# A change to a kernel

A Trainium2 kernel in raw Bass. Each change is traced through the code before it is run; then its result is given, and at the end why.

## The inputs

The reference program's inputs, by name, type and shape:

~~~text
x: float32 [3125, 256]
src: int32 [100000]
dst: int32 [100000]
edge_attr_64: float32 [100000, 64]
edge_weight: float32 [100000]
L0_gnn_w1: float32 [256, 256]
L0_gnn_gamma1: float32 [256]
L0_gnn_beta1: float32 [256]
L0_gnn_w2: float32 [256, 256]
L0_gnn_eps_weight: float32 [1]
L0_gnn_gamma_h: float32 [256]
L0_gnn_beta_h: float32 [256]
L0_mix_W_qkv: float32 [256, 384]
L0_mix_W_out: float32 [128, 256]
L0_mix_b_out: float32 [256]
L0_ffn_Wg: float32 [256, 8]
L0_ffn_bg: float32 [8]
L0_ffn_bias: float32 [8]
L0_ffn_W1: float32 [8, 256, 512]
L0_ffn_b1: float32 [8, 512]
L0_ffn_W2: float32 [8, 512, 256]
L0_ffn_b2: float32 [8, 256]
L1_gnn_Wq: float32 [256, 256]
L1_gnn_bq: float32 [256]
L1_gnn_Wk: float32 [256, 256]
L1_gnn_bk: float32 [256]
L1_gnn_Wv: float32 [256, 256]
L1_gnn_bv: float32 [256]
L1_gnn_We: float32 [64, 32]
L1_gnn_be: float32 [32]
L1_gnn_Wo: float32 [256, 256]
L1_gnn_bo: float32 [256]
L1_gnn_ln1_g: float32 [256]
L1_gnn_ln1_b: float32 [256]
L1_gnn_ln2_g: float32 [256]
L1_gnn_ln2_b: float32 [256]
L1_gnn_W1: float32 [256, 1024]
L1_gnn_b1: float32 [1024]
L1_gnn_W2: float32 [1024, 256]
L1_gnn_b2: float32 [256]
L1_gnn_alpha: float32 [1]
L1_gnn_beta: float32 [1]
L1_mix_Wq: float32 [256, 256]
L1_mix_bq: float32 [256]
L1_mix_Wk: float32 [256, 256]
L1_mix_bk: float32 [256]
L1_mix_Wv: float32 [256, 256]
L1_mix_bv: float32 [256]
L1_mix_Wo: float32 [256, 256]
L1_mix_bo: float32 [256]
L1_mix_W1: float32 [256, 1024]
L1_mix_b1: float32 [1024]
L1_mix_W2: float32 [1024, 256]
L1_mix_b2: float32 [256]
L1_mix_ln1_g: float32 [256]
L1_mix_ln1_b: float32 [256]
L1_mix_ln2_g: float32 [256]
L1_mix_ln2_b: float32 [256]
L1_ffn_Wr: float32 [256, 8]
L1_ffn_br: float32 [8]
L1_ffn_W1: float32 [8, 256, 512]
L1_ffn_b1: float32 [8, 512]
L1_ffn_W2: float32 [8, 512, 256]
L1_ffn_b2: float32 [8, 256]
L1_ffn_gamma: float32 [256]
L1_ffn_beta: float32 [256]
~~~

## The kernel

This version passes the check below. Parts that the changes do not touch are left out, as marked.

~~~python
from collections import namedtuple
from contextlib import ExitStack, contextmanager
import concourse.bass as bass
from concourse import mybir
F32 = mybir.dt.float32
I32 = mybir.dt.int32
U32 = mybir.dt.uint32
BF16 = mybir.dt.bfloat16
ACT = mybir.ActivationFunctionType
ALU = mybir.AluOpType
AX = mybir.AxisListType
N, D, E, ED = 3125, 256, 100000, 64
P = 128
NT = -(-N // P)
NP = NT * P
KB = D // P
SUBS = 2
# ... lines 18 to 20 left out
NI = 416
# ... lines 22 to 24 left out
WS = 16
WI = WS // SUBS
NW = NS // WS
PAD_DST = NP - 1
H, DH = 8, 32
# ... lines 30 to 33 left out
VW = DH + 1
KV = D + H * VW
# ... lines 36 to 39 left out
def hold(eng, sem, value, ticks):
    eng.wait_ge(sem, value)
    eng.sem_inc(ticks, 1)
# ... lines 43 to 54 left out
    sh.semaphores = 0
def stage_copy_edges(nc, sh, x, dst, src, ew):
    R, W = 125, E // 125
    with ExitStack() as ctx:
        def sb(name, shape, dt=F32):
            return ctx.enter_context(nc.sbuf_tensor(name, shape, dt))
        def sem(name):
            return ctx.enter_context(semaphore(nc, sh, name))
# ... lines 63 to 65 left out
        after = sb("after", [R, W], I32)
# ... lines 67 to 122 left out
def stage_sort(nc, sh, ef):
    J = EP // P
    BANKS = [(c, min(512, NP - c)) for c in range(0, NP, 512)]
    with ExitStack() as ctx:
        def sb(n, shape, dt=F32):
            return ctx.enter_context(nc.sbuf_tensor(f"sort_{n}", shape, dt))
        def sem(n):
            return ctx.enter_context(semaphore(nc, sh, f"sort_{n}"))
# ... lines 131 to 140 left out
        to = sb("to", [P, 1], I32)
# ... lines 142 to 145 left out
        bank = ctx.enter_context(nc.psum_tensor("sort_bank", [P, 7, 512], F32))
        turned = ctx.enter_context(nc.psum_tensor("sort_turned", [P, 512], F32))
        loaded = sem("loaded")
        made = sem("made")
# ... lines 150 to 163 left out
        with nc.Block() as block:
            @block.sync
            def _(sp):
                with sp.If(sp.value_load(sh.unsorted[0:1, 0:1], min_val=0, max_val=P) != 0):
# ... lines 168 to 170 left out
                    sp.sem_inc(column_out, 16)
                    with sp.Fori(0, J) as j:
# ... lines 173 to 176 left out
                        sp.dma_start(sh.ef_p[:, bass.ds(j * P, P)], column[:, :]).then_inc(column_out, 16)
                    sp.wait_ge(column_out, 16 * J + 16)
            @block.gpsimd
            def _(pool):
                with pool.If(pool.value_load(sh.unsorted[0:1, 0:1], min_val=0, max_val=P) != 0):
                    pool.iota(arrays[3][:, :], pattern=[[1, J]], base=0, channel_multiplier=J).then_inc(made, 1)
                    pool.iota(node_i[:, :], pattern=[[1, NP]], base=0, channel_multiplier=0).then_inc(made, 1)
                    pool.affine_select(out=earlier[:, :], in_=sh.ones[:, :], compare_op=ALU.is_gt, fill=0.0,
                                       base=0, pattern=[[1, P]], channel_multiplier=-1).then_inc(made, 1)
# ... lines 186 to 198 left out
            def _(pe):
                with pe.If(pe.value_load(sh.unsorted[0:1, 0:1], min_val=0, max_val=P) != 0):
# ... lines 201 to 204 left out
                    pe.wait_ge(made, 3)
# ... lines 206 to 211 left out
                    with pe.Fori(0, J) as j:
                        hold(pe, row_in, 16 * j + 16, pe_ticks)
                        pe.transpose(turned[0:ED, 0:P], row[:, :], sh.ident[:, :]).then_inc(turn_ready, 1)
            @block.vector
            def _(dve):
                with dve.If(dve.value_load(sh.unsorted[0:1, 0:1], min_val=0, max_val=P) != 0):
                    dve.memset(start[:, :], 0.0)
                    dve.wait_ge(loaded, 48)
                    dve.wait_ge(made, 3)
# ... lines 221 to 227 left out
                    dve.sem_inc(here_ready, 1)
# ... lines 229 to 236 left out
                    with dve.Fori(0, J) as j:
                        dve.tensor_scalar(here[:, :], node[:, :], dst_f[:, bass.ds(j, 1)], None, ALU.is_equal)
                        dve.drain()
                        dve.sem_inc(here_ready, 1)
# ... lines 241 to 243 left out
                        dve.sem_inc(here_ready, 1)
# ... lines 245 to 250 left out
                    dve.sem_inc(sent_out, 4)
                    with dve.Fori(0, J) as j:
# ... lines 253 to 257 left out
                        dve.sem_inc(send_ready, 1)
                    with dve.Fori(0, J) as j:
# ... lines 260 to 262 left out
                        dve.sem_inc(order_ready, 1)
# ... lines 264 to 266 left out
                        dve.sem_inc(column_ready, 1)
def stage_edge_tables(nc, sh):
    with ExitStack() as ctx:
        def sb(name, shape, dt=F32):
            return ctx.enter_context(nc.sbuf_tensor(name, shape, dt))
        def sem(name):
            return ctx.enter_context(semaphore(nc, sh, name))
# ... lines 274 to 281 left out
        tiles = sb("tiles", [P, 2, NCH])
        count = sb("count", [P, NCH])
        through = sb("through", [P, NCH])
        before = sb("before", [P, NCH])
# ... lines 286 to 308 left out
        bank = ctx.enter_context(nc.psum_tensor("bank", [P, 3, 512], F32))
        wide, turned = bank[:, 0:2, :], bank
# ... lines 311 to 322 left out
        ids_in = sem("ids_in")
# ... lines 324 to 330 left out
        with nc.Block() as block:
            @block.sync
            def _(sp):
                with nc.allow_non_contiguous_dma(reason="two words of each chunk"):
                    d = sh.dst_p.rearrange("(a c e) -> a c e", a=1, e=EC)
                    sp.dma_start(ends[:, 0, :], d[:, :, 0]).then_inc(ends_in, 16)
                    sp.dma_start(ends[:, 1, :], d[:, :, EC - 1]).then_inc(ends_in, 16)
                    sp.wait_ge(chunks_ready, 1)
# ... lines 339 to 345 stand in the diff
                    sp.dma_start(sh.xn_d[g * TU * P:(g + 1) * TU * P, :].rearrange("(t p) f -> p t f", p=P),
                                 sh.xn[:, g * TU:(g + 1) * TU, :]).then_inc(stored, 16)
                sp.wait_ge(goal_ready, 1)
                sp.dma_start(sh.goal_d.rearrange("(b p) e -> p b e", b=NBK), goal[0:HB, :, :]).then_inc(ids_in, 16)
                sp.wait_ge(key_ready, 1)
                sp.dma_start(sh.key_d.rearrange("(b p) e -> p b e", b=NBK), key[0:HB, :, :]).then_inc(ids_in, 16)
                sp.wait_ge(ids_in, 64)
                sp.wait_ge(stored, 16 * TG)
            @block.gpsimd
            def _(pool):
# ... lines 356 to 359 left out
                for b in range(NBK):
                    for to, of in ((dst_r[0:HB, b, :], sh.dst_p), (src_r[0:HB, b, :], sh.src_p),
                                   (rows[0:HB, 2, b, :], sh.ew_p)):
                        pool.indirect_dma_start(to, None, of.rearrange("(c e) -> c e", e=EC),
# ... lines 364 to 366 left out
            def _(pe):
# ... lines 368 to 371 left out
                for t in range(NT):
# ... lines 373 to 375 left out
                    for k in range(KB):
                        last = pe.transpose(norm_turned[:, t % TU, k * P:(k + 1) * P], sh.xn[:, t, k * P:(k + 1) * P],
                                            sh.ident[:, :])
                    last.then_inc(norm_turn_ready, 1)
                pe.wait_ge(rows_ready, 1)
                for a in range(3):
                    for b in range(NBK):
# ... lines 383 to 385 left out
                        for k in range(SUBS):
# ... lines 387 to 401 left out
            def _(dve):
# ... lines 403 to 479 left out
                for a, to in enumerate((sh.lane_of, sh.src_of, sh.weight_of)):
                    for n in range(2):
                        dve.wait_ge(turned_ready, 2 * a + n + 1)
                        dve.tensor_copy(to[:, n * 2 * HB * SUBS:(n + 1) * 2 * HB * SUBS]
                                        .rearrange("p (b i k) -> p b k i", b=2, k=SUBS),
                                        turned[:, (2 * a + n) % 3, 0:2 * HB * SUBS]
                                        .rearrange("p (b k i) -> p b k i", b=2, k=SUBS)).then_inc(turned_kept, 1)
def stage_norm(nc, sh, name, load=None, table=None, turn=True, source=None, to=None, gain=None, shift=None,
               table_stored=None):
    with ExitStack() as ctx:
        def sb(n, shape, dt=F32):
            return ctx.enter_context(nc.sbuf_tensor(f"{name}_{n}", shape, dt))
        def sem(n):
            return ctx.enter_context(semaphore(nc, sh, f"{name}_{n}"))
# ... lines 494 to 498 left out
        turned = ctx.enter_context(nc.psum_tensor(f"{name}_turned", [P, TU, 512], F32))
# ... lines 500 to 508 left out
        with nc.Block() as block:
            @block.sync
            def _(sp):
# ... lines 512 to 519 left out
                if table is not None:
                    for g in range(TG):
                        sp.wait_ge(rows_ready, TU * (g + 1))
                        sp.dma_start(table[g * TU * P:(g + 1) * TU * P, :].rearrange("(t p) f -> p t f", p=P),
                                     to[:, g * TU:(g + 1) * TU, :]).then_inc(table_stored, 16)
            @block.vector
            def _(dve):
# ... lines 527 to 529 left out
                if source is None:
                    dve.sem_inc(rows_ready, NT)
# ... lines 532 to 548 left out
            def _(act):
# ... lines 550 to 552 left out
                if turn:
                    if gain is not None:
                        act.wait_ge(affine_in, 32)
                    act.sem_inc(turn_used, TU)
                    with act.Fori(0, TG) as g:
                        for u in range(TU):
                            hold(act, turn_ready, TU * g + (u + 1), act_ticks)
                            if gain is None:
                                act.activation(sh.xt[:, :, bass.ds((TU * g + u) * P, P)],
                                               turned[:, u, 0:KB * P].rearrange("p (k n) -> p k n", k=KB),
                                               ACT.Copy).then_inc(turn_used, 1)
# ... lines 564 to 578 left out
def stage_aggregate(nc, sh, ef_t, we, be, wk, wv, wq_t, w_out, b_out, eps_w, gnn0_loads):
    HD = P
    UI = 2 * WI
    NB = UI * SUBS
# ... lines 583 to 585 left out
    W = D + 1
    WE = WS * P // 2
    BIG = 1.0e30
    with ExitStack() as ctx:
        def sb(n, shape, dt=F32):
            return ctx.enter_context(nc.sbuf_tensor(f"agg_{n}", shape, dt))
        def sem(n):
            return ctx.enter_context(semaphore(nc, sh, f"agg_{n}"))
        rows = sb("rows", [P, NB, W])
        member = sb("member", [P, NB // 2, P])
# ... lines 596 to 623 left out
        sums = ctx.enter_context(nc.psum_tensor("agg_sums", [P, 4, 512], F32))
# ... lines 625 to 632 left out
        added = sem("added")
# ... lines 634 to 664 left out
        with nc.Block() as block:
            @block.sync
            def _(sp):
# ... lines 668 to 671 left out
                def feats_load(n, p):
                    with sp.If(unsorted == 0):
                        sp.dma_start(feats[0:ED, p, :], ef_t[:, bass.ds(n * WE, WE)]).then_inc(feats_in[p], 16)
                    with sp.If(unsorted != 0):
                        sp.dma_start(feats[0:ED, p, :], sh.ef_p[:, bass.ds(n * WE, WE)]).then_inc(feats_in[p], 16)
# ... lines 677 to 683 left out
                for to, of in gnn0_loads:
                    sp.dma_start(to, of).then_inc(sh.gnn0_in, 16)
# ... lines 686 to 696 left out
                def ep_store(n, p):
                    sp.wait_ge(ep_ready, 2 * n + 2)
                    sp.dma_start(sh.ep_d[bass.ds(n * WI, WI)].rearrange("c p f -> p c f"),
                                 ep[:, p, :].rearrange("p (c f) -> p c f", c=WI)).then_inc(ep_out[p], 16)
# ... lines 701 to 727 left out
            def _(act):
# ... lines 729 to 744 left out
                act.sem_inc(ep_out[0], 16)
                act.sem_inc(ep_out[1], 16)
                items(0, KEYS_AT)
                for g, (c, w) in enumerate(COLS):
                    act.wait_ge(keys_ready, g + 1)
                    act.activation(kt[:, c:c + w], keys[:, g % 2, 0:w], ACT.Copy).then_inc(keys_kept, 1)
# ... lines 751 to 754 left out
                for t in range(NT):
# ... lines 756 to 758 left out
                    act.activation(ke[:, t % 2, :], turned[:, t % 2, 0:P], ACT.Copy).then_inc(turn_kept, 1)
# ... lines 760 to 770 left out
            def _(dve):
# ... lines 772 to 775 left out
                def add_sums(b):
                    _, tiles = nc.values_load_multi_w_load_instructions(
                        sh.tile_id[0:1, BI * b:BI * (b + 1)], engines=(mybir.EngineType.DVE,), min_val=0, max_val=NT - 1)
                    for n, t in enumerate(tiles):
                        dve.wait_ge(summed, WI + BI * b + n + 1)
                        a = sh.acc_rows[:, bass.ds(t, 1), 0:W].rearrange("p a w -> p (a w)")
                        dve.tensor_tensor(a, a, sums[:, n, 0:W], ALU.add).then_inc(added, 1)
# ... lines 783 to 801 left out
                dve.sem_inc(added, 4)
# ... lines 803 to 863 left out
            def _(pe):
# ... lines 865 to 873 left out
                def sum_items(b):
                    for j in range(BI * b, BI * (b + 1)):
                        pe.wait_ge(added, j + 1)
# ... lines 877 to 887 left out
                pe.sem_inc(summed, WI)
# ... lines 889 to 901 left out
                pe.wait_ge(added, 4 + UI * ZSUM_AT)
                def turn(t):
                    if t >= 2:
                        pe.wait_ge(turn_kept, t - 1)
                    pe.transpose(turned[:, t % 2, 0:P], kt[:, t * P:(t + 1) * P], sh.ident[:, :]).then_inc(turn_ready, 1)
# ... lines 907 to 943 left out
def stage_gnn0(nc, sh):
    NG = len(COLS)
    with ExitStack() as ctx:
        def sb(n, shape, dt=F32):
            return ctx.enter_context(nc.sbuf_tensor(f"gnn0_{n}", shape, dt))
        def ps(n, shape, dt=F32):
            return ctx.enter_context(nc.psum_tensor(f"gnn0_{n}", shape, dt))
        def sem(n):
            return ctx.enter_context(semaphore(nc, sh, f"gnn0_{n}"))
# ... lines 953 to 967 left out
        bank = ps("bank", [P, 4, 512])
# ... lines 969 to 1118 left out
FB = F1 // P
GT = 4
# ... lines 1121 to 1124 left out
        def sb(n, shape, dt=F32):
            return ctx.enter_context(nc.sbuf_tensor(f"gate_{n}", shape, dt))
        def sem(n):
            return ctx.enter_context(semaphore(nc, sh, f"gate_{n}"))
# ... lines 1129 to 1189 left out
GS = 256
EX = 8
# ... lines 1192 to 1195 left out
def stage_moe(nc, sh, w1_of, w2_of, b1_of, b2_of, function):
    A = GS // P
    with ExitStack() as ctx:
        def sb(n, shape, dt=F32):
            return ctx.enter_context(nc.sbuf_tensor(f"moe_{n}", shape, dt))
        def ps(n, shape, dt=F32):
            return ctx.enter_context(nc.psum_tensor(f"moe_{n}", shape, dt))
        def sem(n):
            return ctx.enter_context(semaphore(nc, sh, f"moe_{n}"))
        earlier = sb("earlier", [P, P])
        chosen = sb("chosen", [P, NT, EX])
        through = sb("through", [P, EX, NT])
        total = sb("total", [P, EX])
        before = sb("before", [P, EX])
# ... lines 1210 to 1213 left out
        at = sb("at", [P, NT, EX])
# ... lines 1215 to 1242 left out
        hidden = sb("hidden", [P, FB, GS])
# ... lines 1244 to 1247 left out
        bank, inverse = turned[:, 0], turned[:, 1]
        made = sem("made")
# ... lines 1250 to 1267 left out
        with nc.Block() as block:
# ... lines 1269 to 1281 left out
            def _(pool):
                pool.affine_select(out=earlier[:, :], in_=sh.ones[:, :], compare_op=ALU.is_gt, fill=0.0,
                                   base=0, pattern=[[1, P]], channel_multiplier=-1).then_inc(made, 1)
                pool.iota(pair_i[:, :, :], pattern=[[2 * P, NT], [1, 2]], base=1, channel_multiplier=2).then_inc(made, 1)
                pool.iota(spare_i[:, :], pattern=[[P, HI]], base=SPARE + 1, channel_multiplier=1).then_inc(made, 1)
# ... lines 1287 to 1308 left out
            def _(pe):
# ... lines 1310 to 1333 left out
                pe.wait_ge(made, 1)
                pe.wait_ge(total_ready, 1)
                pe.matmul(bank[:, 0:EX], earlier[:, :], total[:, :], start=True, stop=True)
                pe.matmul(bank[:, EX:2 * EX], sh.ones[:, :], total[:, :], start=True, stop=True).then_inc(summed, 1)
# ... lines 1338 to 1344 left out
                pe.sem_inc(turn_ready, 2)
                pe.sem_inc(down_ready, 2)
# ... lines 1347 to 1361 left out
            def _(act):
                def keep(q):
                    act.activation(cols[:, q, :, :].rearrange("p k n -> p (k n)"), turned[:, q, :], ACT.Copy
                                   ).then_inc(cols_ready, 1)
# ... lines 1366 to 1372 left out
                act.sem_inc(cols_ready, 1)
# ... lines 1374 to 1386 left out
            def _(dve):
# ... lines 1388 to 1394 left out
                dve.wait_ge(made, 3)
# ... lines 1396 to 1457 left out
                dve.sem_inc(y_ready, 2)
                dve.sem_inc(y_free, 2)
# ... lines 1460 to 1466 left out
def stage_ffg(nc, sh, w1_of, w2_of, b1_of, mix_gain):
    with ExitStack() as ctx:
        def sb(n, shape, dt=F32):
            return ctx.enter_context(nc.sbuf_tensor(f"ffg_{n}", shape, dt))
        def sem(n):
            return ctx.enter_context(semaphore(nc, sh, f"ffg_{n}"))
# ... lines 1473 to 1476 left out
        hidden = sb("hidden", [P, FB, GT * P])
# ... lines 1478 to 1499 left out
        with nc.Block() as block:
# ... lines 1501 to 1540 left out
            def _(act):
# ... lines 1542 to 1545 left out
                def keep(g):
                    act.wait_ge(turn_ready, g + 1)
                    c = g * GT * P
                    w = min(GROUPS[g][1] * P, N - c)
                    for k in range(KB):
                        last = act.activation(sh.xt[:, k, c:c + w], up[:, k, 0:w], ACT.Copy,
                                              accum_out=sh.col_sums[:, k, g:g + 1])
                        if w < GROUPS[g][1] * P:
                            last = act.activation(sh.xt[:, k, c + w:NP], up[:, k, w:NP - c], ACT.Copy)
                    last.then_inc(turn_kept, 1)
# ... lines 1556 to 1625 left out
def stage_ffx(nc, sh, w1_of, w2_of, b1_of, gamma, beta, out):
    with ExitStack() as ctx:
        def sb(n, shape, dt=F32):
            return ctx.enter_context(nc.sbuf_tensor(f"ffx_{n}", shape, dt))
        def sem(n):
            return ctx.enter_context(semaphore(nc, sh, f"ffx_{n}"))
# ... lines 1632 to 1635 left out
        hidden = sb("hidden", [P, FB, GT * P])
# ... lines 1637 to 1652 left out
        added = sem("added")
        stored = sem("stored")
        with nc.Block() as block:
            @block.sync
            def _(sp):
# ... lines 1658 to 1663 left out
                for g, tiles in GROUPS:
                    sp.wait_ge(added, g + 1)
# ... lines 1666 to 1718 left out
            def _(dve):
# ... lines 1720 to 1726 left out
                def finish(g):
# ... lines 1728 to 1740 left out
                    dve.tensor_tensor(sh.x[:, a, :], sh.x[:, a, :], sh.work[:, a, :], ALU.add).then_inc(added, 1)
# ... lines 1742 to 1767 left out
def stage_mid(nc, sh, w, bq, bk, bv, g5, s5, wk, wq, wv, wo, mbq, mbk, mbv, bo, g3, s3, gain3, shift3, b2):
    NG = len(COLS)
    NB = NG * KB
    YB, RB, TB, KVB, PB = 10, 8, 4, 4, 3
    LEAD = 2
    with ExitStack() as ctx:
        def sb(n, shape, dt=F32):
            return ctx.enter_context(nc.sbuf_tensor(f"mid_{n}", shape, dt))
        def ps(n, shape, dt=F32):
            return ctx.enter_context(nc.psum_tensor(f"mid_{n}", shape, dt))
        def sem(n):
            return ctx.enter_context(semaphore(nc, sh, f"mid_{n}"))
# ... lines 1780 to 1809 left out
        values = kv[:, :, D:KV].rearrange("p q (h v) -> p q h v", h=H)
# ... lines 1811 to 1817 left out
        bank = out[:, :, :, :].rearrange("p a b c -> p (a b) c")
# ... lines 1819 to 1869 left out
        with nc.Block() as block:
# ... lines 1871 to 1908 left out
            def _(pe):
# ... lines 1910 to 1920 left out
                def collect(t):
                    pe.wait_ge(phi_k_ready, t + 1)
                    rows = min(P, N - t * P)
                    for k in range(KB):
                        pe.matmul(zsum[:, k, 0:D], kr[0:rows, t % PB, k * P:(k + 1) * P], sh.xn[0:rows, t, :],
                                  start=(t == 0), stop=False, skip_group_check=True)
                        last = pe.matmul(zsum[:, k, D:D + 1], kr[0:rows, t % PB, k * P:(k + 1) * P], sh.ones[0:rows, 0:1],
                                         start=False, stop=(t == NT - 1), skip_group_check=True)
                    last.then_inc(zsummed, 1)
# ... lines 1930 to 2363 left out
def stage_flash(nc, sh, w1, w2, b1):
    G = WS // 4
    W = H * VW
    LO, HI_ = slice(0, D), slice(D, KV)
    BIG = 1.0e30
    with ExitStack() as ctx:
        def sb(n, shape, dt=F32):
            return ctx.enter_context(nc.sbuf_tensor(f"flash_{n}", shape, dt))
        def ps(n, shape, dt=F32):
            return ctx.enter_context(nc.psum_tensor(f"flash_{n}", shape, dt))
        def sem(n):
            return ctx.enter_context(semaphore(nc, sh, f"flash_{n}"))
        ring = sh.store[:, 0:2 * WS * KV].rearrange("p (s c) -> p s c", c=KV)
# ... lines 2377 to 2380 left out
        hidden = sb("hidden", [P, FB, P])
        goal = sb("goal", [P, 2, WS * P], BF16)
        mem_t = sb("mem_t", [P, 2, 512])
        member = sb("member", [P, 2, 4, P])
# ... lines 2385 to 2394 left out
        own_i = sb("own_i", [P, WS], I32)
        row_j = sb("row_j", [P, 1])
        row_i = sb("row_i", [P, 2], I32)
# ... lines 2398 to 2403 left out
        back = sb("back", [H, WS + 1])
        carry = sb("carry", [H, 2, WS])
        fall = sb("fall", [H, 1])
# ... lines 2407 to 2412 stand in the diff
        up = ps("up", [P, 512])
        down = ps("down", [P, 512])
        st, ends, carried, pt = small[:, 0:P], small[0:H, P:P + 2 * WS], small[:, 160:160 + 2 * WS], small[:, 192:192 + P + H]
# ... lines 2416 to 2443 left out
        sums_done = sem("sums_done")
        rescaled = sem("rescaled")
        added = sem("added")
        up_ready = sem("up_ready")
# ... lines 2448 to 2458 stand in the diff
            body(Window(0, 0, 1), None, None)
            for i in range(0, NT):
                body(Window(2 * i + 1, 1, i + 1), Window(2 * i, 0, i + 1), (i, 0))
# ... lines 2462 to 2464 left out
        with nc.Block() as block:
            @block.sync
            def _(sp):
# ... lines 2468 to 2471 left out
                def load(w, p, first=False):
                    if not first:
                        sp.wait_ge(off_ready, G * w - G)
                    sp.dma_start(goal[:, p, :], sh.goal_d[bass.ds(WI * w, WI), :].rearrange("(a i) e -> a (i e)", a=1)
# ... lines 2476 to 2478 left out
                    for n in range(WI):
                        c = sp.value_load(sh.chunk_id[0:1, bass.ds(WI * w + n, 1)], min_val=0, max_val=NCH - 1)
                        sp.dma_start(ep[:, p, n * SUBS:(n + 1) * SUBS, :].rearrange("p k d -> p (k d)"),
                                     sh.ep_d[bass.ds(c, 1)].rearrange("c p f -> p (c f)")).then_inc(ep_in[p], 16)
                    if not first:
                        sp.wait_ge(p_ready, w - 1)
                    lines = sh.flags_d[bass.ds(WS * w, WS)].rearrange("j n e -> j (n e)")
# ... lines 2486 to 2488 left out
                    sp.dma_start(steps[:, p, :], sh.steps_d[bass.ds(w, 1), :].to_broadcast([H, 4 * WS + 1])
# ... lines 2490 to 2493 left out
                for i in range(1, NT):
# ... lines 2495 to 2497 left out
                    sp.dma_start(xt_s[:, :, :], sh.xt_d[bass.ds(i, 1)].rearrange("t p k n -> p (t k) n")).then_inc(xt_in, 16)
                load(NW - 2, 0)
                load(NW - 1, 1)
                sp.wait_ge(sums_done, 2 * WI + WI * (NW - 1))
                sp.dma_start(sh.x[:, :, :], sh.x_d).then_inc(sh.x_back, 16)
                sp.wait_ge(sums_done, 2 * WI + WI * NW)
                sp.dma_start(sh.xn[:, :, :], sh.xn2_d).then_inc(sh.xn_back, 16)
            @block.gpsimd
            def _(pool):
                pool.iota(own_i[:, :], pattern=[[1, WS]], base=0, channel_multiplier=0).then_inc(iotas, 1)
                pool.iota(row_i[:, 0:1], pattern=[[1, 1]], base=0, channel_multiplier=1).then_inc(iotas, 1)
                def gather(w, p):
                    for g in range(G):
                        hold(pool, sums_done, WI * w + (2 * g + 2), pool_ticks)
                        for k in range(4):
                            s = p * WS + 4 * g + k
                            c = WS * w + 4 * g + k
                            pool.indirect_dma_start(ring[:, s, :], None, sh.kv_d,
# ... lines 2516 to 2521 left out
            def _(pe):
                pe.sem_inc(sums_done, 2 * WI)
                pe.sem_inc(down_ready, 1)
                pe.wait_ge(heads_ready, 1)
                pe.transpose(small[0:H, 0:P], row_head[:, :], sh.ident[:, :]).then_inc(heads_ready, 1)
                pe.wait_ge(heads_kept, 1)
                def ask(s, g, tiles):
                    pe.wait_ge(mem_t_ready, G * s.at + (g + 1))
                    if not (isinstance(s.at, int) and s.at == 0 and g == 0):
                        pe.wait_ge(mult_done, G * s.at + g)
                    for n in range(2):
                        t = tiles[2 * g + n]
                        for k in range(SUBS):
                            c = n * SUBS + k
# ... lines 2536 to 2557 stand in the diff
                        pe.wait_ge(exp_ready, a.at + 1)
                        pe.transpose(st, scaled[:, :], sh.ident[:, :]).then_inc(st_ready, 1)
                    if ffn is not None:
                        i, half = ffn
# ... lines 2562 to 2570 left out
                    if s is not None:
                        ask_tiles = tile_numbers(pe, s)
                    if a is not None:
                        pe.wait_ge(z_ready, a.at + 1)
# ... lines 2575 to 2578 left out
                    if a is not None:
                        pe.wait_ge(chain_ready, a.at + 1)
                        pe.matmul(carried, head_row[:, :], carry[:, :, :].rearrange("h a j -> h (a j)"),
                                  start=True, stop=True).then_inc(carry_ready, 1)
                    if ffn is not None:
                        pe.wait_ge(hidden_ready, 2 * i + (half + 2))
                        pe.wait_ge(down_added, i + 1)
                        for m in range(FB):
                            last = pe.matmul(down[:, 0:D], hidden[:, m, :], w2_s[:, half * FB + m, :],
                                             start=(half == 0 and m == 0), stop=(half == 1 and m == FB - 1))
                        last.then_inc(down_ready, 1)
                    if a is not None:
                        pe.wait_ge(p_ready, a.at + 1)
                        pe.transpose(pt[:, 0:P], low[:, :], sh.ident[:, :])
                        pe.matmul(pt[:, P:P + H], first_hot[:, :], diag[:, :], start=True, stop=True).then_inc(back_ready, 1)
# ... lines 2594 to 2622 stand in the diff
                act.sem_inc(hidden_ready, 1)
                act.sem_inc(exp_ready, 1)
                act.wait_ge(heads_ready, 2)
                act.activation(head_row[:, :], small[0:H, 0:P], ACT.Copy).then_inc(heads_kept, 1)
                def place(s, g):
                    n = G * s.at + g
                    if g == 0:
                        act.wait_ge(goal_in[s.side], 16 * s.turn)
                    if not (isinstance(n, int) and n < 2):
                        act.wait_ge(query_ready, n - 1)
                    act.activation(mem_t[:, g % 2, :], goal[:, s.side, g * 512:(g + 1) * 512], ACT.Abs,
# ... lines 2634 to 2637 left out
                def belong(a, g):
                    hold(act, sums_done, WI * a.at + (2 * g + 2 * WI - 2), act_ticks)
                    for k in range(4):
                        act.activation(member[:, g % 2, k, :], sh.lane[:, :], ACT.Abs, scale=-1.0,
                                       bias=sh.lane_of[:, bass.ds(WS * a.at + (4 * g + k), 1)])
                    act.drain()
# ... lines 2644 to 2653 stand in the diff
                        place(s, 0)
                    if s is not None:
                        place(s, 1)
                    if ffn is not None:
# ... lines 2658 to 2660 left out
                        act.wait_ge(down_ready, 2 * i + (half + 1))
                        for m in range(FB):
                            last = act.activation(hidden[:, m, :], up[:, m * P:(m + 1) * P], ACT.Relu,
                                                  bias=b1_s[:, half * FB + m:half * FB + m + 1])
# ... lines 2665 to 2697 stand in the diff
                dve.wait_ge(iotas, 2)
                dve.tensor_scalar(row_i[:, 1:2], row_i[:, 0:1], WS - 1, None, ALU.bitwise_and)
                dve.tensor_scalar(row_i[:, 0:1], row_i[:, 0:1], WS.bit_length() - 1, None, ALU.arith_shift_right)
# ... lines 2701 to 2704 left out
                dve.drain()
                dve.tensor_scalar(bar[:, :], own[:, :], row_j[:, 0:1], -4.0 * BIG, ALU.not_equal, ALU.mult)
                dve.tensor_scalar(row_head[:, :], own[:, 0:H], sides[:, 0:1], None, ALU.is_equal)
# ... lines 2708 to 2713 stand in the diff
                    dve.wait_ge(gathered[s.side][g], 64 * s.turn)
                    if g == 0:
                        dve.wait_ge(ep_in[s.side], 16 * WI * s.turn)
                    r = key_rows(s, g).rearrange("p k (h d) -> p k h d", h=H)
                    dve.tensor_tensor(r, r, ep[:, s.side, 4 * g:4 * g + 4, :].unsqueeze(2).to_broadcast([P, 4, H, DH]), ALU.add
                                      ).then_inc(add_done, 1)
                def mult(s, g):
                    dve.wait_ge(add_done, G * s.at + (g + 1))
                    dve.wait_ge(query_ready, G * s.at + (g + 1))
                    r = key_rows(s, g)
                    dve.tensor_tensor(r, r, query[:, :].rearrange("p (k f) -> p k f", k=4), ALU.mult).then_inc(mult_done, 1)
                def reduce(s, g):
                    dve.wait_ge(mult_done, G * s.at + (g + 1))
# ... lines 2727 to 2729 left out
                def scale(s):
                    dve.wait_ge(reduce_done, G * s.at + G)
                    dve.scalar_tensor_tensor(
                        out=scaled[:, :].rearrange("p (h j) -> p j h", h=H),
                        in0=dots[:, :].rearrange("p (j h) -> p j h", h=H), scalar=float(DH) ** -0.5,
                        in1=sh.weight_of[:, bass.ds(WS * s.at, WS)].unsqueeze(2).to_broadcast([P, WS, H]),
                        op0=ALU.mult, op1=ALU.mult).then_inc(scaled_ready, 1)
                def within(a):
                    dve.wait_ge(flags_in[a.side], 16 * (H + 1) * a.turn)
                    dve.wait_ge(st_ready, a.at + 1)
                    dve.tensor_tensor_scan(ahead[:, :], flags[:, a.side, 0, :], st, -BIG, ALU.add, ALU.max)
                    dve.drain()
                    dve.tensor_tensor_scan(top[:, ::-1], flags[:, a.side, 1, ::-1], ahead[:, ::-1], -BIG, ALU.add, ALU.max)
# ... lines 2743 to 2745 left out
                def across(a):
                    dve.wait_ge(ends_ready, a.at + 1)
                    dve.tensor_tensor_scan(run[:, 1:WS + 1], steps[:, a.side, WS:2 * WS], ends[:, 0:WS], run[:, 0:1],
                                           ALU.add, ALU.max)
                    dve.tensor_tensor_scan(back[:, WS - 1::-1], steps[:, a.side, 4 * WS - 1:3 * WS - 1:-1],
                                           ends[:, 2 * WS - 1:WS - 1:-1], -BIG, ALU.add, ALU.max)
                    dve.tensor_scalar(first_hot[:, :], sh.lane[0:H, :], steps[:, a.side, 4 * WS:4 * WS + 1], None, ALU.is_equal)
                    dve.drain()
                    dve.tensor_tensor(carry[:, 0, :], steps[:, a.side, 0:WS], run[:, 0:WS], ALU.add)
                    dve.tensor_tensor(carry[:, 1, :], steps[:, a.side, 2 * WS:3 * WS], back[:, 1:WS + 1], ALU.add)
                    dve.tensor_scalar(fall[:, :], run[:, 0:1], back[:, 0:1], 0.0, ALU.subtract, ALU.min)
                    dve.drain().then_inc(chain_ready, 1)
                    dve.tensor_scalar(diag[:, :], sh.ident[0:H, 0:H], fall[:, 0:1], None, ALU.mult)
                    dve.tensor_copy(run[:, 0:1], run[:, WS:WS + 1])
                def lower(a):
                    dve.wait_ge(carry_ready, a.at + 1)
# ... lines 2762 to 2765 left out
                    dve.drain()
                    for n in range(2):
                        dve.scalar_tensor_tensor(out=top[:, :], in0=flags[:, a.side, 2 + n, :], scalar=sides[:, n:n + 1],
# ... lines 2769 to 2778 stand in the diff
                    e = pa[:, 0:P].rearrange("p (h j) -> p j h", h=H)[:, 4 * g:4 * g + 4, :]
                    dve.tensor_tensor(r, r, e.unsqueeze(3).to_broadcast([P, 4, H, VW]), ALU.mult).then_inc(pv_ready, 1)
                def body(s, a, ffn):
                    if s is not None:
                        add(s, 0)
                    if a is not None:
                        within(a)
                        across(a)
                    if s is not None:
                        add(s, 1)
                    if a is not None:
                        lower(a)
# ... lines 2791 to 2798 stand in the diff
                        mult(s, 1)
                        add(s, 2)
                    if a is not None:
# ... lines 2802 to 2814 left out
                    if ffn is not None and ffn[1] == 1:
                        i = ffn[0]
                        dve.wait_ge(down_ready, 2 * i + 3)
                        w = sh.work[:, bass.ds(i, 1), :].rearrange("p a f -> p (a f)")
                        dve.tensor_tensor(w, w, down[:, 0:D], ALU.add).then_inc(down_added, 1)
                windows(dve, body)
def stage_attention_out(nc, sh, wo, bo, alpha, beta, b2, mix_shift):
    with ExitStack() as ctx:
        def sb(n, shape, dt=F32):
            return ctx.enter_context(nc.sbuf_tensor(f"ao_{n}", shape, dt))
        def sem(n):
            return ctx.enter_context(semaphore(nc, sh, f"ao_{n}"))
# ... lines 2827 to 2832 left out
        at = sb("at", [P, 2, KB, P])
        out = sb("out", [P, 2, D])
        turned = ctx.enter_context(nc.psum_tensor("ao_turned", [P, 2, 512], F32))
# ... lines 2836 to 2916 left out
def stage_route(nc, sh, wr, br, b2):
    X8 = 8
    CAPACITY = float(-(-N * 5 // (4 * X8)))
    with ExitStack() as ctx:
        def sb(n, shape, dt=F32):
            return ctx.enter_context(nc.sbuf_tensor(f"route_{n}", shape, dt))
        def sem(n):
            return ctx.enter_context(semaphore(nc, sh, f"route_{n}"))
# ... lines 2925 to 2935 left out
        bank = ctx.enter_context(nc.psum_tensor("route_bank", [P, 2, 512], F32))
# ... lines 2937 to 2942 left out
        with nc.Block() as block:
# ... lines 2944 to 2967 left out
            def _(dve):
# ... lines 2969 to 3015 left out
                dve.tensor_tensor(v[0:X8, 7, :], dense[0:X8, :], sh.ident[0:X8, 0:X8], ALU.mult)
# ... lines 3017 to 3019 left out
                dve.tensor_copy(sh.b2_row[:, :], bank[:, 1, 0:D])
def build(nc, a, out):
    with ExitStack() as ctx:
        def sb(name, shape, dt=F32):
            return ctx.enter_context(nc.sbuf_tensor(name, shape, dt))
# ... lines 3025 to 3028 left out
        sh = Shared()
        sh.first_semaphore, sh.semaphores = 150, 0
        sh.dst_p = dram("dst_p", (EP,), I32)
        sh.src_p = dram("src_p", (EP,), I32)
        sh.ew_p = dram("ew_p", (EP,))
        sh.order_d = dram("order_d", (EP,), I32)
        sh.ef_p = dram("ef_p", (ED, EP))
        sh.tile_d = dram("tile_d", (NI,), I32)
        sh.chunk_d = dram("chunk_d", (NI,), I32)
        sh.key_d = dram("key_d", (NI, EC))
        sh.goal_d = dram("goal_d", (NI, EC), BF16)
        sh.xn_d = dram("xn_d", (NP, D))
        sh.y_d = dram("y_d", (SPARE + NGS * GS, D))
        sh.kv_d = dram("kv_d", (NP, KV))
        sh.ep_d = dram("ep_d", (NCH, P, SUBS * DH))
        sh.flags_d = dram("flags_d", (NS, 4, P))
        sh.steps_d = dram("steps_d", (NW, 4 * WS + 1))
        sh.x_d = dram("x_d", (P, NT, D))
        sh.xn2_d = dram("xn2_d", (P, NT, D))
        sh.xt_d = dram("xt_d", (NT, P, KB, P))
        sh.ident = sb("ident", [P, P])
        sh.lane = sb("lane", [P, P])
        sh.unsorted = sb("unsorted", [1, 1], I32)
# ... lines 3052 to 3058 stand in the diff
        sh.weight_of = sb("weight_of", [P, NS])
        sh.store = sb("store", [P, 3 * NT * D])
        sh.x = sh.store[:, 0:NT * D].rearrange("p (t f) -> p t f", t=NT)
        sh.xn = sh.store[:, NT * D:2 * NT * D].rearrange("p (t f) -> p t f", t=NT)
        sh.xt = sh.store[:, 2 * NT * D:3 * NT * D].rearrange("p (k n) -> p k n", k=KB)
        sh.acc_rows = sb("acc", [P, NT, H * VW])
        sh.acc = sh.acc_rows[:, :, :].rearrange("p t (h v) -> p t h v", h=H)
        sh.beta = sb("beta", [P, 1])
        sh.pair = sb("pair", [P, NT, 2])
        sh.expert = sb("expert", [P, 2], I32)
        sh.share = sb("share", [P, 2])
        sh.col_sums = sb("col_sums", [P, KB, NGR])
        sh.gathered = [ctx.enter_context(nc.semaphore(f"gathered{q}")) for q in range(16)]
        sh.past = [0] * 16
        sh.met = [[ctx.enter_context(nc.semaphore(f"met{p}{g}")) for g in range(WS // 4)] for p in range(2)]
        sh.x_in = ctx.enter_context(nc.semaphore("x_in"))
        sh.gnn0_in = ctx.enter_context(nc.semaphore("gnn0_in"))
        sh.x_back = ctx.enter_context(nc.semaphore("x_back"))
        sh.xn_back = ctx.enter_context(nc.semaphore("xn_back"))
        sh.xn_stored = ctx.enter_context(nc.semaphore("xn_stored"))
# ... lines 3079 to 3094 left out
        stage_norm(nc, sh, "n1", source=sh.x, to=sh.xn, table=sh.xn_d, table_stored=sh.xn_stored)
# ... lines 3096 to 3107 left out
        sh.q = sb("q", [P, NT, D])
        sh.work = sb("work", [P, NT, D])
# ... lines 3110 to 3123 left out
        sh.b2_row = sb("b2_row", [P, D])
# ... lines 3125 to 3173 left out
~~~

## The check

Each version is built for the chip and then run in the instruction-level simulator with its race detector on. The run must end, and the outputs must be finite and agree with the reference within bounds. A version can fail by a data race, a semaphore race, a deadlock, NaN or inf, wrong values, a read of memory that it has not written, or a refusal by the build. The simulator fills memory that was never written with NaN and refuses most reads of bytes that still belong to an earlier tile. The race detector takes semaphore waits and drains, with what follows from them, as order. Queue order serves between TensorE's matmuls and transposes, except in the row-tile case below; on another engine it does not order a compute instruction's write after an earlier compute instruction's read, whatever the distance. It also counts as data races, when nothing orders them, two engines on one PSUM bank and 32-partition quadrant, reads included; two matmuls from different row tiles of one tiling mode into one bank and quadrant; and two Pool instructions in which different Q7 cores both read or both write the same 16 partitions, the cores being counted from each operand's start partition. A wait on an engine's compute instruction covers its earlier compute instructions. Most reads of SBUF or PSUM bytes last written under another tensor's name are refused, padding included.

## Change 1, to the kernel above

~~~diff
--- before.py
+++ after.py
@@ -339,7 +339,7 @@
                     sp.dma_start(sh.tile_d.rearrange("(b p) -> p b", b=NBK), tclip_i[0:HB, :]).then_inc(ids_out, 16)
                     sp.dma_start(sh.chunk_d.rearrange("(b p) -> p b", b=NBK), chunk_i[0:HB, :]).then_inc(ids_out, 16)
                 sp.wait_ge(ids_out, 32)
-                sp.dma_start(sh.tile_id[:, 0:NI], sh.tile_d.rearrange("(a i) -> a i", a=1)).then_inc(ids_in, 16)
+                sp.dma_start(sh.tile_id[0:1, :], sh.tile_d.rearrange("(a i) -> a i", a=1)).then_inc(ids_in, 16)
                 sp.dma_start(sh.chunk_id[:, 0:NI], sh.chunk_d.rearrange("(a i) -> a i", a=1)).then_inc(ids_in, 16)
                 for g in range(TG):
                     sp.wait_ge(norm_ready, TU * (g + 1))
@@ -2407,6 +2407,12 @@
         diag = sb("diag", [H, H])
         first_hot = sb("first_hot", [H, P])
         pa = sb("pa", [P, P + H])
+        clear_l = sb("clear_l", [1, P], BF16)
+        clear_r = sb("clear_r", [1, 1], BF16)
+        bank_id, open_id = sh.tile_id[32:33, :], sh.tile_id[64:65, :]
+        opens = hidden[0:1, :, :].rearrange("p m n -> p (m n)")[:, 0:NI]
+        turns = member[0:1].rearrange("p q k n -> p (q k n)")[:, 0:NI]
+        none = member[0:1].rearrange("p q k n -> p (q k n)")[:, 512:512 + NI]
         query = ps("query", [P, 4 * D])
         sums = ps("sums", [P, 3, 512])
         small = ps("small", [P, 512])
@@ -2448,11 +2454,20 @@
         hidden_ready = sem("hidden_ready")
         down_ready = sem("down_ready")
         down_added = sem("down_added")
+        banks_ready = sem("banks_ready")
+        def numbers(eng, w, table, least, most):
+            _, values = nc.values_load_multi_w_load_instructions(
+                table[0:1, bass.ds(WI * w.at, WI)], engines=[eng.engine], min_val=least, max_val=most,
+                skip_runtime_bounds_check_because="the table was made on the chip within these bounds")
+            return values
         def tile_numbers(eng, w):
-            _, values = nc.values_load_multi_w_load_instructions(
-                sh.tile_id[0:1, bass.ds(WI * w.at, WI)], engines=[eng.engine], min_val=0, max_val=NT - 1,
-                skip_runtime_bounds_check_because="the table was clamped to 0 .. NT - 1 when it was made")
-            return values
+            return numbers(eng, w, sh.tile_id, 0, NT - 1)
+        def bank_numbers(eng, w):
+            return numbers(eng, w, bank_id, 1, 2)
+        def open_numbers(eng, w):
+            return numbers(eng, w, open_id, 0, 2)
+        def running(bank):
+            return sums[:, bass.ds(bank, 1), 0:W].rearrange("p a w -> p (a w)")
         def after(s):
             return Window(s.at + 1, 1 - s.side, s.turn + s.side)
         def windows(eng, body):
@@ -2536,22 +2551,21 @@
                             last = pe.matmul(query[:, c * D:(c + 1) * D], mem_t[:, g % 2, c * P:(c + 1) * P],
                                              sh.q[:, bass.ds(t, 1), :], start=True, stop=True)
                     last.then_inc(query_ready, 1)
-                def collect(a, n):
-                    g = n // 2
+                def collect(a, g, banks, opened):
                     pe.wait_ge(member_ready, G * a.at + (g + 1))
                     pe.wait_ge(pv_ready, G * a.at + (g + 1))
-                    if n < 2:
-                        pe.wait_ge(added, WI * a.at + (n + 1))
-                    for k in range(SUBS):
-                        c = n % 2 * SUBS + k
-                        pe.matmul(sums[:, n % 3, 0:W], member[:, g % 2, c, :], ring[:, a.side * WS + 4 * g + c, HI_],
-                                  start=(k == 0), stop=False)
-                def fold(a, n, tiles):
-                    pe.wait_ge(rescaled, a.at + 1)
-                    pe.wait_ge(added, WI * a.at + (n + 2))
-                    pe.matmul(sums[:, n % 3, 0:W], sh.ident[:, :],
-                              sh.acc[:, bass.ds(tiles[n], 1), :, :].rearrange("p a h v -> p (a h v)"),
-                              start=False, stop=True).then_inc(sums_done, 1)
+                    if g == 0:
+                        pe.wait_ge(rescaled, a.at + 1)
+                    if WI * a.at + 2 * g > 0:
+                        pe.wait_ge(added, WI * a.at + 2 * g)
+                    for n in (2 * g, 2 * g + 1):
+                        pe.matmul(sums[:, bass.ds(opened[n], 1), 511:512].rearrange("p a w -> p (a w)"), clear_l[:, :], clear_r[:, :],
+                                  start=True, stop=True)
+                        for k in range(SUBS):
+                            c = n % 2 * SUBS + k
+                            last = pe.matmul(running(banks[n]), member[:, g % 2, c, :], ring[:, a.side * WS + 4 * g + c, HI_],
+                                             start=False, stop=(k == SUBS - 1), skip_group_check=True)
+                        last.then_inc(sums_done, 1)
                 def body(s, a, ffn):
                     if a is not None:
                         pe.wait_ge(scaled_ready, a.at + 1)
@@ -2594,29 +2608,19 @@
                     if s is not None:
                         ask(s, 1, ask_tiles)
                     if a is not None:
-                        tiles = tile_numbers(pe, a)
-                        collect(a, 0)
-                        fold(a, 0, tiles)
-                        collect(a, 1)
-                        fold(a, 1, tiles)
-                        collect(a, 2)
-                        collect(a, 3)
-                        fold(a, 2, tiles)
+                        banks, opened = bank_numbers(pe, a), open_numbers(pe, a)
+                        collect(a, 0, banks, opened)
                     if s is not None:
                         ask(s, 2, ask_tiles)
                     if a is not None:
-                        fold(a, 3, tiles)
-                        collect(a, 4)
-                        collect(a, 5)
-                        fold(a, 4, tiles)
+                        collect(a, 1, banks, opened)
                     if s is not None:
                         ask(s, 3, ask_tiles)
                     if a is not None:
-                        fold(a, 5, tiles)
-                        collect(a, 6)
-                        fold(a, 6, tiles)
-                        collect(a, 7)
-                        fold(a, 7, tiles)
+                        collect(a, 2, banks, opened)
+                        collect(a, 3, banks, opened)
+                    else:
+                        pe.wait_ge(banks_ready, 1)
                 windows(pe, body)
             @block.scalar
             def _(act):
@@ -2644,10 +2648,11 @@
                     act.activation(member[:, g % 2].rearrange("p k n -> p (k n)"),
                                    member[:, g % 2].rearrange("p k n -> p (k n)"), ACT.Relu, bias=sh.ones[:, 0:1],
                                    scale=-1.0).then_inc(member_ready, 1)
-                def keep(a, n, tiles):
-                    act.wait_ge(sums_done, WI * a.at + (2 * WI + n + 1))
-                    act.activation(sh.acc[:, bass.ds(tiles[n], 1), :, :].rearrange("p a h v -> p (a h v)"),
-                                   sums[:, n % 3, 0:W], ACT.Copy).then_inc(added, 1)
+                def keep(a, g, tiles, banks):
+                    act.wait_ge(sums_done, WI * a.at + (2 * WI + 2 * g + 2))
+                    for n in (2 * g, 2 * g + 1):
+                        act.activation(sh.acc[:, bass.ds(tiles[n], 1), :, :].rearrange("p a h v -> p (a h v)"),
+                                       running(banks[n]), ACT.Copy).then_inc(added, 1)
                 def body(s, a, ffn):
                     more = s is not None and not (isinstance(s.at, int) and s.at == NW - 1)
                     if a is None:
@@ -2665,33 +2670,34 @@
                         last.then_inc(hidden_ready, 1)
                     if a is not None:
                         belong(a, 0)
-                        tiles = tile_numbers(act, a)
+                        tiles, banks = tile_numbers(act, a), bank_numbers(act, a)
                         act.wait_ge(back_ready, a.at + 1)
                         act.activation(pa[:, :], pt, ACT.Exp).then_inc(exp_ready, 1)
                         belong(a, 1)
-                        keep(a, 0, tiles)
+                        keep(a, 0, tiles, banks)
                     if s is not None:
                         place(s, 2)
                     if a is not None:
-                        keep(a, 1, tiles)
                         belong(a, 2)
-                        keep(a, 2, tiles)
+                        keep(a, 1, tiles, banks)
                     if s is not None:
                         place(s, 3)
                     if a is not None:
-                        keep(a, 3, tiles)
                         belong(a, 3)
-                        keep(a, 4, tiles)
+                        keep(a, 2, tiles, banks)
                     if more:
                         place(after(s), 0)
                     if a is not None:
-                        for n in range(5, WI):
-                            keep(a, n, tiles)
+                        keep(a, 3, tiles, banks)
+                    else:
+                        act.wait_ge(banks_ready, 1)
                 windows(act, body)
             @block.vector
             def _(dve):
-                dve.sem_inc(added, 2)
                 dve.sem_inc(down_added, 1)
+                dve.memset(clear_l[:, :], 0.0)
+                dve.memset(clear_r[:, :], 0.0)
+                dve.memset(sums[:, :, :], 0.0)
                 dve.memset(sh.acc[:, :, :, :], 0.0)
                 dve.memset(run[:, :], -BIG)
                 dve.memset(back[:, :], -BIG)
@@ -2708,6 +2714,27 @@
                 dve.drain()
                 dve.tensor_scalar(own[:, :], own[:, :], row_j[:, 0:1], None, ALU.is_equal)
                 dve.drain().then_inc(heads_ready, 1)
+                dve.tensor_copy(turns, sh.tile_id[0:1, :])
+                dve.memset(opens[:, 0:1], 1.0)
+                dve.memset(none, 0.0)
+                dve.drain()
+                dve.tensor_tensor(opens[:, 1:NI], turns[:, 1:NI], turns[:, 0:NI - 1], ALU.not_equal)
+                dve.drain()
+                dve.tensor_tensor_scan(turns, opens, none, 0.0, ALU.add, ALU.max)
+                dve.drain()
+                dve.tensor_copy(bank_id[:, :], turns)
+                dve.drain()
+                dve.tensor_scalar(bank_id[:, :], bank_id[:, :], 1, None, ALU.bitwise_and)
+                dve.drain()
+                dve.tensor_copy(turns, bank_id[:, :])
+                dve.drain()
+                dve.tensor_scalar(turns, turns, 1.0, None, ALU.add)
+                dve.drain()
+                dve.tensor_tensor(opens, opens, turns, ALU.mult)
+                dve.tensor_copy(bank_id[:, :], turns)
+                dve.drain()
+                dve.tensor_copy(open_id[:, :], opens)
+                dve.drain().then_inc(banks_ready, 1)
                 def key_rows(s, g):
                     return ring[:, s.side * WS + 4 * g:s.side * WS + 4 * g + 4, LO]
                 def add(s, g):
@@ -2769,10 +2796,11 @@
                                                  in1=top[:, :], op0=ALU.add, op1=ALU.max)
                         dve.drain()
                     dve.tensor_tensor(low[:, :], st, top[:, :], ALU.subtract).then_inc(p_ready, 1)
-                def rescale(a, tile):
+                def rescale(a, bank):
                     dve.wait_ge(exp_ready, a.at + 2)
-                    dve.wait_ge(added, WI * a.at + 2)
-                    r = sh.acc[:, bass.ds(tile, 1), :, :].rearrange("p a h v -> p (a h) v")
+                    if a.at > 0:
+                        dve.wait_ge(added, WI * a.at)
+                    r = running(bank).rearrange("p (h v) -> p h v", h=H)
                     dve.tensor_tensor(r, r, pa[:, P:P + H].unsqueeze(2).to_broadcast([P, H, VW]), ALU.mult).then_inc(rescaled, 1)
                 def weigh(a, g):
                     r = ring[:, a.side * WS + 4 * g:a.side * WS + 4 * g + 4, HI_].rearrange("p k (h v) -> p k h v", h=H)
@@ -2791,8 +2819,8 @@
                     if s is not None:
                         mult(s, 0)
                     if a is not None:
-                        tile = dve.value_load(sh.tile_id[0:1, bass.ds(WI * a.at, 1)], min_val=0, max_val=NT - 1)
-                        rescale(a, tile)
+                        bank = dve.value_load(bank_id[0:1, WI * a.at:WI * a.at + 1], min_val=1, max_val=2)
+                        rescale(a, bank)
                         weigh(a, 0)
                         weigh(a, 1)
                     if s is not None:
@@ -3052,7 +3080,7 @@
         sh.ones = sb("ones", [P, P])
         sh.ones_b = sb("ones_b", [1, P], BF16)
         sh.minus_row = sb("minus_row", [P, 1])
-        sh.tile_id = sb("tile_id", [1, NI], I32)
+        sh.tile_id = sb("tile_id", [P, NI], I32)
         sh.chunk_id = sb("chunk_id", [1, NI], I32)
         sh.src_of = sb("src_of", [P, NS + 2 * WS], I32)
         sh.lane_of = sb("lane_of", [P, NS])
~~~

### Trace

1. The hunks, in order.
- Line 342: the load of `sh.tile_id` names partition 0 only.
- Line 2410: new `clear_l` [1,128] and `clear_r` [1,1] in bf16; `bank_id` and `open_id` on partitions 32 and 64 of `sh.tile_id`; fp32 scratch `opens` in `hidden`, `turns` and `none` in `member`.
- Line 2457: semaphore `banks_ready`; `bank_numbers` (1..2), `open_numbers` (0..2), `running(bank)`.
- PE: `fold` goes with its waits on `rescaled` and `added`; `collect` takes a group of two items, with a clearing matmul each; a wait on `banks_ready`.
- ACT: `keep` copies two items after one wait on `sums_done`; a wait on `banks_ready`.
- DVE: `sem_inc(added, 2)` goes; memsets of `clear_l`, `clear_r`, `sums`; the tables are built; `rescale` works on PSUM.
- Line 3083: `sh.tile_id` grows to [P, NI].

2. Shapes and space. WS = 16, WI = 8, G = 4, W = 8·33 = 264. The windows run from 0 to 51, and 52·8 = 416 = NI. `turns` takes elements 0..415 of `member`, `none` 512..927, out of 2·4·128 = 1024. The Relu loop reads `up[:, m*P:(m+1)*P]` from 512 columns, which suggests FB = 4 and 512 elements for `opens`; F1 is left out. `sh.tile_id` keeps 1664 bytes per partition, since a one-partition tensor reserves those bytes everywhere. No PSUM tensor is added. Space does not stop the build.

3. The tables. `opens[0] = 1`, and `opens[i] = 1` where the tile changes. The scan gives the running count. Then `bank = (count & 1) + 1`, and `open = opens · bank`. Tiles 0,0,1,1,2 give counts 1,1,2,2,3, banks 2,2,1,1,2 and opens 2,0,1,0,2. A drain stands between each write and its read. `tensor_tensor(opens, opens, turns)` and `tensor_copy(bank_id, turns)` only share a read. All two-input instructions have both inputs on partition 0; partitions 32 and 64 appear as single inputs or outputs. Every table entry is written before `banks_ready` rises.

4. Is the scratch free of later writers? ACT writes `hidden` and `member` only where `ffn` or `a` is set. The first `body` has neither and ends in `act.wait_ge(banks_ready, 1)`. PE ends its first body with the same wait, so its loads of `bank_id` and `open_id`, its reads of `clear_l` and `clear_r` and its writes to `sums` follow the drained memsets. DVE loads `bank_id` after its own final drain. These waits order all three.

5. The written-bits. The Trainium skill, "PSUM — Partial Sum Buffer", states that a first matmul clears the bits, not the data, of the whole bank on the quadrants written, and that VectorE writes leave the bits alone. The clearing matmul has M = 128 and writes column 511 of bank `opened[n]`. For an opening item the first `member` matmul overwrites columns 0..263 and the second adds. For a continuing item the clear hits the unused bank 0, and both matmuls add to the rescaled sum. The accumulation is sound.

6. Counts. `sums_done` starts at 16 and gains one per item, as `fold` gave it. `keep` waits for 8a + 16 + 2g + 2: 18 at (0,0), 24 at (0,3), 432 at (51,3), which is the total that SP waits for. `added` now starts at 0. PE waits for 8a + 2g: nothing at (0,0), 2 at (0,1), 8 at (1,0), 414 at (51,3). Each value means that all earlier groups are kept. `rescale` waits for 8a, and PE at g = 0 waits for `rescaled` ≥ a + 1. So PE, ACT and DVE take the banks in turn, with no overlap.

7. Is there a cycle? ACT runs `belong(0)`, Exp, `belong(1)`, `keep(0)`, `place(s,2)`, `belong(2)`, `keep(1)`. `belong(2)` needs `sums_done` ≥ 8a + 18, which `collect(0)` gives. PE runs `collect(0)`, `ask(s,2)`, `collect(1)`. `ask(s,2)` needs `place(s,2)`, which follows `keep(0)`, and `mult(s,1)`, which DVE issues after `rescale` and `weigh(0)`, `weigh(1)`. `collect(2)` needs `belong(2)` and `keep(1)`, both fed by earlier collects. `place(after(s),0)` needs `ask(s,2)`, already issued. DVE lines 2802 to 2814 are left out and are unchanged. The printed waits form no cycle.

8. Does the pairing lose a sum? `keep` for group g runs only after both items are accumulated. Same tile twice: both copies write the total after item 2g+1. Two tiles: the banks differ, so each copy reads its own tile. Opening at 2g reuses the bank of two tiles back, whose last copy is covered by the `added` wait. Opening at 2g+1 reuses the bank of the tile before item 2g's tile, whose items all lie in earlier groups. Values hold provided each tile's items are consecutive, which the sorted edge order suggests; the lines that build `tile_d` are left out.

9. The rescale target. Before, `acc[tile of item 8a]` was scaled. Now the bank of item 8a is scaled. If the item continues a tile, the bank holds that tile's running sum, equal to the old `acc` row. If it opens a tile, stale finite data is scaled and then overwritten, matching the old zero row. At a = 0 the bank holds the memset zeros. The operand is one fp32 PSUM input with an fp32 PSUM output, which is legal on DVE.

10. The neighbours in `keep`. One wait, `act.wait_ge(sums_done, ... 2 * g + 2)`, precedes two activations that write `sh.acc[:, bass.ds(tiles[n], 1), :, :]`. No drain or wait on `added` lies between them. There are 416 items over at most 25 tiles, about 16 items per tile, so most groups have `tiles[2g] == tiles[2g+1]`. Both activations then write the same 1056 bytes per partition.

11. Was that pair ordered before? The old `fold(n)` waited for `added` ≥ 8a + n + 2; with the offset of 2 that meant that `keep(n-1)` had completed. `keep(n)` then waited for the `sums_done` of `fold(n)`. So consecutive writes to one `acc` row had a semaphore chain between them. That chain now exists only between groups: PE waits for `added` ≥ 8a + 2g, and `keep(g)` waits for that group's `sums_done`. Inside a group it is gone. The check grants queue order between TensorE's matmuls and transposes, except in the row-tile case; for other engines it takes semaphore waits and drains. It names write after read explicitly and does not list write after write on ScalarE as ordered. Both writes carry identical values, but nothing orders them.

12. Weighing. Steps 2 to 9 close: operands are legal, tables are written before use, the banks pass in turn, and the sums match. The one unordered pair is that of steps 10 and 11, two ScalarE writes to the same `acc` row. It arises on every schedule, in the first group whose two items share a tile, probably group 0 of window 0. The doubt is whether the detector accepts queue order for two writes on one engine; if it does, the version should pass. The forecast is a data race on `sh.acc`.

Verdict before the run: it fails with a data race (chance of passing: 42 in 100).

### Result

The version failed with a data race.

~~~text
RaceCondition: Single-core race (core 0)
WRITE(acc) without proper synchronization with prior op WRITE(acc) which is Activation instruction #1576, but this WRITE is only synchronized with Activation instructions through #1574.
Prior Instruction I-49023 : ACT Activation out=[dt.float32@acc_set:R[Activation_tmp_49021][[6600, 128], [1, 264]]] in=[dt.float32@flash_sums_set:R[Activation_tmp_49015][[1536, 128], [1, 264]], 0, 1, 0] func=ActivationFunctionType.Copy  update:S[flash_added]++1
Current Instruction I-49036 : ACT Activation out=[dt.float32@acc_set:R[Activation_tmp_49034][[6600, 128], [1, 264]]] in=[dt.float32@flash_sums_set:R[Activation_tmp_49028][[1536, 128], [1, 264]], 0, 1, 0] func=ActivationFunctionType.Copy  update:S[flash_added]++1
~~~

## Why change 1 failed

Another version passed the same check. Against the failing version:

~~~diff
--- before.py
+++ after.py
@@ -2648,11 +2648,12 @@
                     act.activation(member[:, g % 2].rearrange("p k n -> p (k n)"),
                                    member[:, g % 2].rearrange("p k n -> p (k n)"), ACT.Relu, bias=sh.ones[:, 0:1],
                                    scale=-1.0).then_inc(member_ready, 1)
-                def keep(a, g, tiles, banks):
-                    act.wait_ge(sums_done, WI * a.at + (2 * WI + 2 * g + 2))
-                    for n in (2 * g, 2 * g + 1):
-                        act.activation(sh.acc[:, bass.ds(tiles[n], 1), :, :].rearrange("p a h v -> p (a h v)"),
-                                       running(banks[n]), ACT.Copy).then_inc(added, 1)
+                def keep(a, n, tiles, banks):
+                    act.wait_ge(sums_done, WI * a.at + (2 * WI + n // 2 * 2 + 2))
+                    if n % 2 == 1:
+                        act.wait_ge(added, WI * a.at + n)
+                    act.activation(sh.acc[:, bass.ds(tiles[n], 1), :, :].rearrange("p a h v -> p (a h v)"),
+                                   running(banks[n]), ACT.Copy).then_inc(added, 1)
                 def body(s, a, ffn):
                     more = s is not None and not (isinstance(s.at, int) and s.at == NW - 1)
                     if a is None:
@@ -2678,17 +2679,19 @@
                     if s is not None:
                         place(s, 2)
                     if a is not None:
+                        keep(a, 1, tiles, banks)
                         belong(a, 2)
-                        keep(a, 1, tiles, banks)
+                        keep(a, 2, tiles, banks)
                     if s is not None:
                         place(s, 3)
                     if a is not None:
+                        keep(a, 3, tiles, banks)
                         belong(a, 3)
-                        keep(a, 2, tiles, banks)
                     if more:
                         place(after(s), 0)
                     if a is not None:
-                        keep(a, 3, tiles, banks)
+                        for n in range(4, WI):
+                            keep(a, n, tiles, banks)
                     else:
                         act.wait_ge(banks_ready, 1)
                 windows(act, body)
~~~

The message reports two ScalarE copies into `acc`, I-49023 and I-49036, each 264 columns with row step 6600 = 25·264, read from `flash_sums`. These are the two trips of `for n in (2 * g, 2 * g + 1)` in `keep`. One wait on `sums_done` precedes both, and no wait or drain lies between them. When `tiles[2g] == tiles[2g+1]` both write the same row. The cover ends at #1574, likely at the drain in `belong`, which leaves the Relu and the first copy, #1576, outside it.

The rule comes from the message: two ScalarE writes to the same bytes need a semaphore wait or a drain; queue order does not count. In the passing kernel `fold` waited for `added` ≥ 8a + n + 2, so copy n − 1 had finished before `sums_done` released copy n. The change kept that chain only between groups.

The repair adds `if n % 2 == 1: act.wait_ge(added, WI * a.at + n)`, which the increment of copy n − 1 meets. This is a real order, not a mask.

The code settles the chip question: equal tiles get equal banks, and both copies follow both accumulations, so they write identical bytes. Only the checker objects (chip not run).

The trace in hindsight. Steps 10 and 11 decided it: they found the two copies behind one wait and the lost chain through `fold`. The result settles the doubt of step 12: the detector does not take queue order as an order between two ScalarE writes. The message names no window or group, so "probably group 0 of window 0" stays a guess. Step 2 inferred FB = 4 and 52 windows from left-out constants, step 7 left some DVE lines unread, and step 8 assumed consecutive items per tile. The passing version alters only `keep` and its calls, so its simulator run is consistent with those assumptions.

To carry over. When a change batches several ScalarE writes with register-held destinations behind one wait, check whether two destinations can coincide, and whether the removed block carried the semaphore chain that ordered them.
